# A change to a kernel

A Trainium2 kernel in Tile. Each change is traced through the code before it is run; then its result is given, and at the end why.

## The inputs

From the reference program:

~~~python
kernel_name = 'mk_seq_postln_d2_jaxref_r8_07a1cf'
~~~

The reference program's inputs, by name, type and shape:

~~~text
L0_attn_x: float32 [2, 1024, 128]
L0_attn_mask: bool [256, 256]
L0_attn_Wq: float32 [128, 128]
L0_attn_Wk: float32 [128, 128]
L0_attn_Wv: float32 [128, 128]
L0_attn_Wout: float32 [128, 128]
L0_ffn_wqkv: float32 [2, 128, 1536]
L0_ffn_q_scale: float32 [2, 64]
L0_ffn_k_scale: float32 [2, 64]
L0_ffn_wo: float32 [2, 512, 128]
L0_ffn_ln_g: float32 [2, 128]
L0_ffn_ln_b: float32 [2, 128]
L0_ffn_w1: float32 [2, 128, 682]
L0_ffn_b1: float32 [2, 682]
L0_ffn_w2: float32 [2, 341, 128]
L0_ffn_b2: float32 [2, 128]
L1_attn_Wq: float32 [2, 128, 128]
L1_attn_Wk: float32 [128, 128]
L1_attn_Wv: float32 [128, 128]
L1_attn_Wo: float32 [128, 256]
L1_ffn_gate_w: float32 [128, 8]
L1_ffn_fc_w: float32 [8, 128, 512]
L1_ffn_proj_w: float32 [8, 512, 128]
~~~

## The kernel

This version passes the check below. Parts that the changes do not touch are left out, as marked.

~~~python
from contextlib import ExitStack
import concourse.bass as bass
import concourse.tile as tile
from concourse import mybir
from concourse._compat import with_exitstack
F32 = mybir.dt.float32
AF = mybir.ActivationFunctionType
ALU = mybir.AluOpType
AX = mybir.AxisListType
P = 128
B = 2
T = 1024
D = 128
NBLK = 2
NT = 4
EPS = 1e-5
MASKED = -1.0e30
C_ID, C_SH, C_CARRY, C_BAND, C_BAND0, C_CAUSAL, C_REV, C_ONE = (
    0, 128, 256, 384, 512, 640, 768, 776,
)
C_TRI, C_ONES, C_REG, C_LE, C_CAP, C_J, C_DEST, C_DUMP = (
    777, 905, 1033, 1041, 1105, 1121, 1143, 1175,
)
E = 8
REGION = 32
ROWS = B * T
GROUPS = 4
SOON = 3
PARTS = (9, 8, 22)
TILES = sum(PARTS)
W = D + 16
C_ALL = C_DUMP + TILES
@with_exitstack
def transformer_kernel(ctx: ExitStack, tc: tile.TileContext, a, out):
    nc = tc.nc
    blocks = [(b, hf) for hf in range(NBLK) for b in range(B)]
    cp = ctx.enter_context(tc.tile_pool(name="const", bufs=1))
    xp = ctx.enter_context(tc.tile_pool(name="x", bufs=3))
    sp = ctx.enter_context(tc.tile_pool(name="small", bufs=3))
    cst = cp.tile([P, C_ALL], F32, name="cst")
    nc.sync.dma_start(cst[:, :C_BAND], a["cst"][:, :C_BAND])
    x = {}
    for b, hf in blocks:
        x[b, hf] = xp.tile([P, NT, D], F32, tag=f"x{b}{hf}", name=f"x0_{b}{hf}")
    for hf in range(NBLK):
# ... lines 46 to 48 left out
    wa = cp.tile([P, 4, D], F32, name="wa")
    for n, w in enumerate(("Wq", "Wk", "Wv", "Wout")):
        nc.scalar.dma_start(wa[:, n, :], a[w])
    for hf in range(NBLK):
# ... lines 53 to 64 left out
    neghalf = cp.tile([P, 1], F32, name="neghalf")
    nc.vector.memset(neghalf, -0.5)
    def transpose_tiles(ps, src, n):
        for i in range(n):
            nc.tensor.transpose(ps[:, i * P : (i + 1) * P], src(i), ident)
    def norm_tiles(n):
        return (
            sp.tile([P, n, 6], F32, tag="ln_st", name="ln_st"),
            sp.tile([P, n, 2], F32, tag="ln_mv", name="ln_mv"),
            sp.tile([P, n], F32, tag="ln_rs", name="ln_rs"),
        )
    def norm_stats(y, tiles, which):
        for i in which:
            nc.vector.bn_stats(tiles[0][:, i, :], y[:, i, :])
        for i in which:
            nc.vector.bn_aggr(tiles[1][:, i, :], tiles[0][:, i, :])
    def norm_power(tiles, n):
        _, mv, rs = tiles
        nc.gpsimd.tensor_scalar_add(rs, mv[:, :, 1], EPS)
        nc.gpsimd.tensor_tensor(rs, rs, neghalf.to_broadcast([P, n]), ALU.pow)
        return mv, rs
    def norm_factors(y, n):
        tiles = norm_tiles(n)
        norm_stats(y, tiles, range(n))
        return norm_power(tiles, n)
    def norm_apply(o, y, factors, which):
        mv, rs = factors
        for i in which:
            nc.vector.tensor_scalar(
                o[:, i, :], y[:, i, :], mv[:, i, 0:1], rs[:, i : i + 1], ALU.subtract, ALU.mult
            )
    AHEAD = 5
    def first_attention(pool, pool2, psm, loads, ws, tab):
        def ring(name):
            return psm.tile([P, 512], F32, tag="ring", bufs=8, name=name)
        UNITS, LATE = 16, 16 + AHEAD
        vps, kts = [], []
        for n in range(3):
            kt = pool.tile([P, T], F32, name=f"kTb{n}")
# ... lines 104 to 106 left out
        for n in range(4):
            qm = pool.tile([P, 512], F32, name=f"qm{n}")
            nc.vector.memset(qm, 0.0)
            qms.append(qm)
        for b in range(B):
            vp = pool.tile([P, 8, 16, 32], F32, name=f"vp{b}")
# ... lines 113 to 115 left out
        def heads(tile):
            return tile.rearrange("(h r) t -> h r t", r=32)
        def prepare_x(b, hf):
            if hf == 0:
                xTs[b] = pool2.tile([P, T], F32, tag="xT", name=f"xT{b}", bufs=1)
                zs[b] = pool2.tile([P, 8, D], F32, tag="z", name=f"z{b}", bufs=1)
                alls[b] = [
                    pool.tile([P, T], F32, tag=f"all{n}", name=f"all{n}{b}") for n in range(2)
                ]
            ps = ring("ps_xT")
            transpose_tiles(ps, lambda i: x[b, hf][:, i, :], 4)
            part = xTs[b][:, hf * 512 : (hf + 1) * 512]
            (nc.vector.tensor_copy if hf else nc.scalar.copy)(part, ps)
        def project(b, hf, n):
            ps = ring("ps_qk")
            part = slice(hf * 512, (hf + 1) * 512)
            nc.tensor.matmul(ps, wa[:, n, :], xTs[b][:, part], start=True, stop=True)
            if n == 0:
                nc.scalar.activation(alls[b][n][:, part], ps, AF.Copy, scale=8.0 ** -0.5)
            else:
                nc.vector.tensor_copy(alls[b][n][:, part], ps)
        def spread(u):
            b, g = divmod(u, 4)
            qa, qb = (qms[(2 * u + hf) % 4] for hf in range(2))
            for h in (1, 3, 0, 2):
                rows, to = slice(32 * g + 8 * h, 32 * g + 8 * h + 8), slice(32 * h, 32 * h + 8)
                nc.sync.dma_start(qa[to, :], alls[b][0][rows, :512])
                (nc.sync if u else nc.scalar).dma_start(kts[u % 3][to, :], alls[b][1][rows, :])
            for h in range(4):
                rows, to = slice(32 * g + 8 * h, 32 * g + 8 * h + 8), slice(32 * h, 32 * h + 8)
                nc.sync.dma_start(qb[to, :], alls[b][0][rows, 512:])
        def keep_q(m):
            qs[m] = pool2.tile([P, 512], F32, tag="q", name=f"q{m}", bufs=5)
            nc.gpsimd.tensor_copy(qs[m], qms[m % 4])
        def prepare_values(b, hf):
            ps = ring("ps_v")
            for i in range(4):
                t = hf * 4 + i
                nc.tensor.matmul(
                    ps[:, i * P : (i + 1) * P], xTs[b][:, t * P : (t + 1) * P], wa[:, 2, :],
                    start=True, stop=True,
                )
            nc.vector.tensor_copy(
                vps[b][:, hf * 4 : hf * 4 + 4, :, 0:8].rearrange("p t h d -> p (t h) d"),
                ps.rearrange("p (n d) -> p n d", d=8),
            )
        mxs, nms = {}, {}
        def max_score(m, h, j):
            q, k = qms[m % 4], kts[m // 2 % 3]
            if h == 0 and j == 0:
                mxs[m] = pool2.tile([P, 4, 4, 2], F32, tag="mx", name=f"mx{m}")
# ... lines 167 to 173 left out
            mx = mxs[m]
            return lambda: nc.vector.reduce_max(mx[:, head, qt, kh : kh + 1], s, axis=AX.X)
        def max_row(m):
            nm = pool2.tile([P, 16], F32, tag="nm", name=f"nm{m}")
            nc.vector.tensor_reduce(
                nm, mxs.pop(m).rearrange("p h t k -> p (h t) k"), AX.X, ALU.max, negate=True
            )
            nms[m] = nm
        def max_shift(m):
            ps = ring("ps_nm")
            nc.tensor.transpose(ps[:16, :P], nms.pop(m), ident)
            row = pool2.tile([16, P], F32, tag="row", name=f"row{m}")
            nc.scalar.copy(row, ps[:16, :P])
            nc.sync.dma_start(
                heads(qs[m])[:, 8:9, :].rearrange("h r (t c) -> h r t c", c=P), row
            )
        prs, avs = {}, {}
        def exp_score(m, h, j):
            q, k = qs[m], kts[m // 2 % 3]
            kt, head = h // 2, (h + 1) % 2 + 2 * j
            if h % 2 == 0 and j == 0:
                prs[m, kt] = pool2.tile([P, 4, 512], F32, tag="pr", name="pr", bufs=3)
            s = ring("s_exp")
            nc.tensor.matmul(
                s, k[32 * head : 32 * head + 32, kt * P : (kt + 1) * P],
                q[32 * head : 32 * head + 32, :], start=True, stop=True,
            )
            pr = prs[m, kt]
            return lambda: nc.scalar.activation(pr[:, head, :], s, AF.Exp)
        def values(m, kt, alone):
            g = m // 2 % 4
# ... lines 205 to 211 left out
            if kt == 0:
                avs[m] = pool2.tile([P, 512], F32, tag="av", name="av")
                (nc.vector.tensor_copy if alone else nc.scalar.copy)(avs[m], ps)
            elif alone:
                nc.vector.tensor_add(avs[m], avs[m], ps)
            else:
                part = pool2.tile([P, 512], F32, tag="avp", name="avp")
                nc.scalar.copy(part, ps)
                nc.gpsimd.tensor_add(avs[m], avs[m], part)
        def divide(m):
            b, g = divmod(m // 2, 4)
            qh = m % 2
            av = avs.pop(m)
            ps = ring("ps_av")
            transpose_tiles(ps, lambda i: av[:, i * P : (i + 1) * P], 4)
            psv = ps.rearrange("p (t h d) -> p t h d", t=4, h=4)
            rd = sp.tile([P, 4, 4], F32, tag="rd", name="rd")
# ... lines 229 to 237 left out
        def finish_z(b, hf):
            if hf == 0:
                zTs[b] = pool2.tile([P, T], F32, tag="xT", name=f"zT{b}", bufs=1)
            ps = ring("ps_zT")
            transpose_tiles(ps, lambda i: zs[b][:, hf * 4 + i, :], 4)
            nc.scalar.copy(zTs[b][:, hf * 512 : (hf + 1) * 512], ps)
        def finish_out(b, hf):
# ... lines 245 to 251 left out
            y = xp.tile([P, NT, D], F32, tag="y", bufs=2, name=f"y{b}{hf}")
# ... lines 253 to 256 left out
            xn = xp.tile([P, NT, D], F32, tag=f"x{b}{hf}", name=f"x1_{b}{hf}")
            finished[b, hf] = xn, y, norm_tiles(NT)
        def finish_stats(b, hf, which):
            xn, y, tiles = finished[b, hf]
            norm_stats(y, tiles, which)
            if which[-1] == NT - 1:
                finished[b, hf] = xn, y, norm_power(tiles, NT)
        def finish_norm(b, hf, which):
            xn, y, factors = finished[b, hf]
            norm_apply(xn, y, factors, which)
            x[b, hf] = xn
        also = {}
        def at(step, f, *args):
            also.setdefault(step, []).append((f, args))
        prepares = [(prepare_x, 0), (prepare_x, 1)]
        prepares += [(project, hf, n) for n, hf in ((1, 0), (1, 1), (0, 0), (0, 1))]
        for u in range(1, UNITS // 2):
            at(32 * u - 20, spread, u)
            for hf in range(2):
                at(32 * u - 4 + 2 * hf, keep_q, 2 * u + hf)
        for i, (f, *args) in enumerate(prepares):
            at(16 * 8 - 44 + 2 * i, f, 1, *args)
        for hf in range(2):
            at(16 * 8 + 4 + 2 * hf, prepare_values, 1, hf)
        for m in range(UNITS):
# ... lines 282 to 284 left out
            if m % 8 == 7:
# ... lines 286 to 289 left out
                pieces += [(finish_norm, hf, h) for hf in range(2) for h in halves]
                for i, (f, *args) in enumerate(pieces):
                    at(LATE + 16 * m + 23 + 4 * i, f, m // 8, *args)
        for i, load in enumerate(loads):
            at(24 + 2 * i, load)
        for t in range(8):
# ... lines 296 to 301 left out
        for hf in range(2):
            prepare_values(0, hf)
        LAG = 2
        due = [(LATE + 16 * m + 2 * kt + 1 + LAG, m, kt) for m in range(UNITS) for kt in range(8)]
        END, LAST = 16 * UNITS, LATE + 16 * UNITS
        t = 0
        while t < LAST or due or also:
            pairs = LATE - 1 > t or t > END
            scores = []
            for step in (t, t + 1) if pairs else (t,):
                m, h = divmod(step, 16)
                me, he = divmod(step - LATE, 16)
# ... lines 314 to 318 left out
            for consume in scores:
                consume()
            t += 2 if pairs else 1
            while due and due[0][0] < t:
                _, m, kt = due.pop(0)
# ... lines 324 to 328 left out
    HID = 341
    CH = [(0, 128), (128, 128), (256, 85)]
    def load_local(pool, layer, dma):
# ... lines 332 to 335 left out
        ):
            stays = layer == 1 and name not in ("wqkv", "wo", "sc")
            w[name] = (wl if stays else pool).tile(shape, F32, tag=f"{name}{layer}", name=f"{name}_{layer}")
        dma(w["wqkv"], a["wqkv"][layer])
        for n, s in enumerate(("q_scale", "k_scale")):
            row = a[s][layer : layer + 1, :]
            dma(w["sc"][:, 0, n, :], row.to_broadcast([P, 64]))
# ... lines 343 to 345 left out
        dma(w["w1"], a["w1"][layer])
        for c, (c0, m) in enumerate(CH):
            dma(w["w2"][:m, c, :], a["w2"][layer, c0 : c0 + m, :])
            for n in range(2):
# ... lines 350 to 357 left out
    def feed_forward(pool2, single, double, ws, x1s, lasts, mbufs=1, gbufs=2):
        ffs = {}
        def ff_shift(layer, b, hf):
# ... lines 361 to 368 left out
            else:
                lasts[layer, b] = xp.tile([P, 64], F32, tag="last", name="last", bufs=2)
                nc.gpsimd.tensor_copy(lasts[layer, b], x1[:, 3, 64:128])
            ffs[layer, b, hf] = {"sh": sh}
        def ff_stats(layer, b, hf):
            x1, sh = x1s[layer, b, hf], ffs[layer, b, hf]["sh"]
            h = pool2.tile([P, NT, D], F32, tag="h", name="h", bufs=2)
            nc.gpsimd.tensor_copy(h[:, :, 0:64], x1[:, :, 0:64])
            nc.vector.tensor_copy(h[:, :, 64:128], sh)
            tiles = norm_tiles(NT)
            norm_stats(h, tiles, range(NT))
            ffs[layer, b, hf] = {"h": h, "ln": tiles}
        def ff_power(layer, b, hf):
            f = ffs[layer, b, hf]
            f["ln"] = norm_power(f["ln"], NT)
        def ff_norm(layer, b, hf):
            f = ffs[layer, b, hf]
            norm_apply(f["h"], f["h"], f["ln"], range(NT))
        def ff_turn(layer, b, hf):
            f, w = ffs[layer, b, hf], ws[layer]
            ps = single("ps_hn")
            transpose_tiles(ps, lambda i: f["h"][:, i, :], NT)
            hnT = pool2.tile([P, 512], F32, tag="hnT", name="hnT", bufs=mbufs)
            nc.scalar.activation(hnT, ps, AF.Identity, scale=w["lng"], bias=w["lnb"])
            xb2 = pool2.tile([P, NT, D], F32, tag="xb2", name="xb2", bufs=2)
            nc.gpsimd.tensor_add(xb2, x1s[layer, b, hf], w["b2"].unsqueeze(1).to_broadcast([P, NT, D]))
            f["hnT"], f["xb2"], f["mts"] = hnT, xb2, []
        def ff_in(layer, b, hf, c):
# ... lines 397 to 404 left out
            gl = pool2.tile([P, 512], F32, tag="gl", name="gl", bufs=gbufs)
# ... lines 406 to 408 left out
        def ff_gate(layer, b, hf, c):
            f, w = ffs[layer, b, hf], ws[layer]
            m = CH[c][1]
            ps, gl = f["parts"].pop(c)
            mt = pool2.tile([P, 512], F32, tag=f"mt{c}", name=f"mt{c}", bufs=mbufs)
            nc.vector.scalar_tensor_tensor(
                mt[:m], ps[:m, :512], w["b1"][:m, 0, c : c + 1], gl[:m], ALU.add, ALU.mult
            )
            f["mts"].append(mt)
        def ff_out(layer, b, hf, which):
            f, w = ffs[layer, b, hf], ws[layer]
            ps = f["ps"] = single("ps_w2")
            for i in which:
                for c, (c0, m) in enumerate(CH):
                    nc.tensor.matmul(
                        ps[:, i * P : (i + 1) * P], f["mts"][c][:m, i * P : (i + 1) * P],
                        w["w2"][:m, c, :], start=(c == 0), stop=(c == 2),
                    )
        def ff_add(layer, b, hf, which):
            f = ffs[layer, b, hf]
            if which[0] == 0:
                f["x2"] = xp.tile([P, NT, D], F32, tag=f"x{b}{hf}", name=f"xf_{b}{hf}")
            part = slice(which[0], which[-1] + 1)
            nc.vector.tensor_add(
                f["x2"][:, part], f["ps"].rearrange("p (t d) -> p t d", d=D)[:, part], f["xb2"][:, part]
            )
            if which[-1] == NT - 1:
                x[b, hf] = ffs.pop((layer, b, hf))["x2"]
        return ff_shift, ff_stats, ff_power, ff_norm, ff_turn, ff_in, ff_gate, ff_out, ff_add
    def last_sum(x_in, b, hf):
        y = xp.tile([P, NT, D], F32, tag="y", bufs=2, name=f"yl{b}{hf}")
        nc.gpsimd.tensor_add(y, x[b, hf], x_in[b, hf])
        factors = norm_factors(y, NT)
        def normed():
            xn = xp.tile([P, NT, D], F32, tag=f"x{b}{hf}", name=f"x2_{b}{hf}")
            norm_apply(xn, y, factors, range(NT))
            x[b, hf] = xn
        return normed
    def scale_table(w, tab, t):
        nc.gpsimd.tensor_mul(tab[:, t], tab[:, t], w["sc"])
    def local_layers(pool, pool2, psl, ws, tab):
        def double(name):
            return psl.tile([P, 1024], F32, tag="d", bufs=3, name=name)
        def single(name):
            return psl.tile([P, 512], F32, tag="s", bufs=2, name=name)
        x_in = dict(x)
        tabls = [tab, pool.tile([P, 8, 2, 2, 64], F32, name="tab1")]
        nc.sync.dma_start(tabls[1], a["tab"].rearrange("(t p) a b d -> p t a b d", p=P))
        VB, VH = 6, 5
        vbufs, vhbufs = [], []
        for n in range(VB):
            v = pool.tile([P, 8, 65], F32, name=f"vb{n}")
            nc.gpsimd.memset(v[:, :, 64:65], 1.0)
            vbufs.append(v)
        for n in range(VH):
            vhbufs.append(pool.tile([P, 8, 65], F32, name=f"vh{n}"))
        N = 32
# ... lines 466 to 469 left out
        kcs = [pool.tile([P, 4, 64], F32, name=f"kc{b}") for b in range(B)]
        hTs, x1s, lasts, st = {}, {}, {}, [{} for _ in range(N)]
        def head(layer, b, hf):
            xb = x[b, hf]
            hT = pool2.tile([P, 513], F32, tag="hT", name="hT", bufs=3)
            ps = single("ps_hT")
            transpose_tiles(ps, lambda i: xb[:, i, :], NT)
            nc.scalar.copy(hT[0:64, 0:512], ps[0:64, :])
            nc.vector.tensor_copy(hT[64:128, 1:513], ps[64:128, :])
            if hf == 0:
                nc.gpsimd.memset(hT[64:128, 0:1], 0.0)
            else:
                nc.gpsimd.tensor_copy(hT[64:128, 0:1], hTs[layer, b, 0][64:128, 512:513])
            hTs[layer, b, hf] = hT
            x1s[layer, b, hf] = xp.tile([P, NT, D], F32, tag=f"x{b}{hf}", name=f"xl_{b}{hf}")
        ff_shift, ff_stats, ff_power, ff_norm, ff_turn, ff_in, ff_gate, ff_out, ff_add = feed_forward(
            pool2, single, double, ws, x1s, lasts
        )
        normed = {}
        def sum_up(b, hf):
            normed[b, hf] = last_sum(x_in, b, hf)
        def project(n):
            layer, b, t = tiles[n]
# ... lines 493 to 500 left out
            s["raw"] = pool2.tile([P, 1024], F32, tag="raw", name="raw", bufs=2)
            for k in (1, 0):
                nc.scalar.copy(s["raw"][:, k * 512 : (k + 1) * 512], ps[:, k * 512 : (k + 1) * 512])
        def rotate(n):
            layer, b, t = tiles[n]
            s = st[n]
            s["t1"] = pool2.tile([P, 2, 8, 64], F32, tag="t1", name="t1", bufs=3)
# ... lines 508 to 511 left out
            s["sq"] = pool2.tile([P, 1024], F32, tag="sq", name="sq", bufs=1)
            s["t2"] = pool2.tile([P, 2, 8, 64], F32, tag="t2", name="t2", bufs=2)
# ... lines 514 to 520 left out
        def squares(n):
            nc.scalar.activation(st[n]["sq"], st[n].pop("raw"), AF.Square)
        def project_v(n):
            layer, b, t = tiles[n]
            s = st[n]
            ps = single("ps_v2")
            nc.tensor.matmul(ps, s["hT"], ws[layer]["wqkv"][:, 1024:1536], start=True, stop=True)
            s["v"], s["vh"] = vbufs[n % VB], vhbufs[n % VH]
            s["v_ps"] = ps
        def keep_v(n):
            layer, b, t = tiles[n]
            s = st[n]
            nc.scalar.copy(s["v"][:, :, 0:64], s.pop("v_ps").rearrange("p (h d) -> p h d", d=64))
            if t:
                nc.sync.dma_start(s["vh"][0:64], st[n - 1 if t % NT else n - 5]["v"][64:128])
            else:
                nc.gpsimd.memset(s["vh"][0:64], 0.0)
            nc.sync.dma_start(s["vh"][64:128], s["v"][0:64])
        def factors(n):
            s = st[n]
            rn = s["rn"] = pool2.tile([P, 16], F32, tag="rn", name="rn", bufs=5)
            nc.vector.reduce_sum(rn, s.pop("sq").rearrange("p (h d) -> p h d", d=64), axis=AX.X)
            nc.vector.tensor_scalar_max(rn, rn, 1e-24)
            nc.gpsimd.tensor_tensor(rn, rn, neghalf.to_broadcast([P, 16]), ALU.pow)
        def rotate_sum(n):
            s = st[n]
            rot = s["rot"] = s["t1"].rearrange("p n h d -> p (n h d)")
            nc.vector.tensor_add(rot, rot, s.pop("t2").rearrange("p n h d -> p (n h d)"))
        def scale_k(n):
            s = st[n]
            k = s["t1"][:, 1]
            nc.gpsimd.tensor_mul(k, k, s["rn"][:, 8:16].unsqueeze(2).to_broadcast([P, 8, 64]))
        def transpose_qk(n):
            layer, b, t = tiles[n]
            s = st[n]
            ps = double("ps_rot")
            transpose_tiles(ps, lambda j: s["rot"][:, j * P : (j + 1) * P], 8)
            s["qT"] = pool2.tile([P, 4, P], F32, tag="qT2", name="qT2", bufs=1)
            kT = s["kT"]
            nc.scalar.copy(kT[:, :, 64:192], ps[:, 512:].rearrange("p (c k) -> p c k", c=4))
            nc.scalar.copy(s["qT"].rearrange("p c q -> p (c q)"), ps[:, :512])
        def keys_before(n):
            layer, b, t = tiles[n]
            kT = st[n]["kT"] = pool2.tile([P, 4, 192], F32, tag="kT2", name="kT2", bufs=4)
            if n and tiles[n - 1][2] == NT - 1:
                nc.gpsimd.tensor_copy(kcs[tiles[n - 1][1]], st[n - 1]["kT"][:, :, 128:192])
            if t == NT:
                nc.gpsimd.tensor_copy(kT[:, :, 0:64], kcs[b])
            elif t:
                nc.gpsimd.tensor_copy(kT[:, :, 0:64], st[n - 1]["kT"][:, :, 128:192])
            else:
                nc.gpsimd.memset(kT[:, :, 0:64], 0.0)
        def scores(n):
# ... lines 574 to 586 left out
            pm = s["pm"] = pool2.tile([P, 8, P], F32, tag="pm", name="pm", bufs=3)
            for r in range(2):
                nc.vector.tensor_add(
                    pm[:, 4 * r : 4 * r + 4, :], psv[:, r],
                    (band0 if t == 0 else band).unsqueeze(1).to_broadcast([P, 4, P]),
                )
            nb = s["nb"] = pool2.tile([P, 8], F32, tag="nb", name="nb", bufs=3)
# ... lines 594 to 598 left out
        def exps(n, ks):
            s = st[n]
            for k in ks:
                head = 2 * (k % 4) + k // 4
                nc.scalar.activation(
                    s["pm"][:, k, :], s["pm"][:, k, :], AF.Exp,
                    scale=s["rn"][:, head : head + 1], bias=s["nb"][:, k : k + 1],
                )
        def transpose_p(n):
            s = st[n]
            ps = double("ps_pT")
            transpose_tiles(ps, lambda k: s["pm"][:, k, :], 8)
            pT = s["pT"] = pool2.tile([P, 8, P], F32, tag="pT", name="pT", bufs=1)
            nc.scalar.copy(pT.rearrange("p n q -> p (n q)"), ps)
        def outputs(n):
            s = st[n]
            ps = s["po"] = double("ps_o")
            for r in range(2):
                for c in range(4):
                    for win in range(2):
                        nc.tensor.matmul(
                            ps[64 * win : 64 * win + 64, r * 512 + c * 65 : r * 512 + (c + 1) * 65],
                            s["pT"][:, 4 * r + c, 64 * win : 64 * win + 64],
                            s["v" if win else "vh"][:, 2 * c + r, :],
                            start=True, stop=True,
                        )
        def divide(n):
            s = st[n]
            po = s.pop("po").rearrange("p (r x) -> p r x", r=2)[:, :, :260].rearrange(
                "p r (c d) -> p r c d", d=65
            )
            rs = sp.tile([P, 2, 4], F32, tag="rs", name="rs", bufs=4)
            nc.vector.reciprocal(rs, po[:, :, :, 64])
            o = s["o"] = pool2.tile([P, 4, 2, 64], F32, tag="o", name="o", bufs=2)
            nc.vector.tensor_mul(
                o.rearrange("p c r d -> p r c d"), po[:, :, :, 0:64],
                rs.unsqueeze(3).to_broadcast([P, 2, 4, 64]),
            )
        def transpose_o(n):
            s = st[n]
            ps = single("ps_oT")
            transpose_tiles(ps, lambda c: s["o"][:, c].rearrange("p r d -> p (r d)"), 4)
            oT = s["oT"] = pool2.tile([P, 4, P], F32, tag="oT", name="oT", bufs=1)
            nc.scalar.copy(oT.rearrange("p c q -> p (c q)"), ps)
        def add_out(n):
            layer, b, t = tiles[n]
            s = st[n]
            ps = single("ps_wo")
            for c in range(4):
                nc.tensor.matmul(
                    ps[:, :D], s["oT"][:, c, :], ws[layer]["wo"][:, c, :], start=(c == 0), stop=(c == 3)
                )
            s["wo_ps"] = ps
        def add_x(n):
            layer, b, t = tiles[n]
            nc.vector.tensor_add(
                x1s[layer, b, t // NT][:, t % NT, :], st[n].pop("wo_ps")[:, :D],
                x_at[layer, b, t // NT][:, t % NT, :],
            )
        x_at = {(0, b, hf): x[b, hf] for b in range(B) for hf in range(NBLK)}
        early, turns, mid, post, gap, late = {}, {}, {}, {}, {}, {}
        def at(when, step, f, *args):
            when.setdefault(step, []).append((f, args))
        def do(when, step):
            for f, args in when.pop(step, ()):
                f(*args)
        def next_head(layer, b, hf):
            x_at[layer, b, hf] = x[b, hf]
            head(layer, b, hf)
        for k in range(7):
            block = layer, b, hf = k // 4, k % 2, k // 2 % 2
            ready = 4 * k + 9
            at(late, ready, ff_shift, *block)
            at(late, ready, ff_stats, *block)
            at(early, ready + 1, ff_power, *block)
            at(mid, ready + 1, ff_norm, *block)
            at(gap, ready + 1, ff_turn, *block)
            at(late, ready + 1, ff_in, *block, 0)
            at(early, ready + 2, ff_gate, *block, 0)
            at(turns, ready + 2, ff_in, *block, 1)
            at(mid, ready + 2, ff_gate, *block, 1)
            at(mid, ready + 2, ff_in, *block, 2)
            at(post, ready + 2, ff_gate, *block, 2)
            for n, half in enumerate(((0, 1), (2, 3))):
                at(turns, ready + 3 + n, ff_out, *block, half)
                at(mid, ready + 3 + n, ff_add, *block, half)
            if layer == 0:
                at(turns, ready + 5, next_head, 1, b, hf)
            else:
                at(late, ready + 4, sum_up, b, hf)
                if hf == 0:
                    at(early, ready + 5, lambda b, hf: normed[b, hf](), b, hf)
        for t in range(8):
            at(late, 4 + t, scale_table, ws[1], tabls[1], t)
        for k, (b, hf) in enumerate(blocks):
            if k:
                at(turns, 4 * k - 2, head, 0, b, hf)
            else:
                head(0, b, hf)
        def run(f, n, *args):
            if 0 <= n < N:
                f(n, *args)
        for step in range(N + 6):
# ... lines 702 to 705 left out
            run(add_x, step - 6)
            do(early, step)
            run(transpose_qk, step - 2)
            run(transpose_p, step - 4)
            do(turns, step)
            run(project, step)
            run(rotate, step)
            do(mid, step)
            run(scores, step - 2)
            do(post, step)
            run(exps, step - 3, range(4))
            run(transpose_o, step - 5)
            run(exps, step - 3, range(4, 8))
            run(outputs, step - 4)
            run(divide, step - 4)
            do(gap, step)
            run(squares, step)
            run(project_v, step)
            run(keep_v, step)
            run(add_out, step - 5)
            do(late, step)
        assert not early and not turns and not mid and not post and not gap and not late
        return normed[0, 1], x_in, x1s, lasts
    def second_attention(pool, pool2, poolf, single, double, route, wc, woc, cs, ws, left):
        N = 16
        tiles = [(b, t) for t in range(8) for b in range(B)]
        kTs = {b: pool.tile([P, T], F32, name=f"kTc{b}") for b in range(B)}
        vs = {b: pool.tile([P, 8, D], F32, name=f"vc{b}") for b in range(B)}
        xTs, ys, st = {}, {}, [{} for _ in range(N)]
        def head(b, hf):
            ps = single("ps_xTc")
            transpose_tiles(ps, lambda i: x[b, hf][:, i, :], NT)
            xTs[b, hf] = pool2.tile([P, 512], F32, tag="xTc", name="xTc", bufs=4)
            nc.scalar.copy(xTs[b, hf], ps)
            ys[b, hf] = pool2.tile([P, NT, D], F32, tag="yc", name=f"yc{b}{hf}", bufs=4)
        def project(n):
            b, t = tiles[n]
            hf, i = divmod(t, NT)
            ps = st[n]["ps"] = single("ps_qkv")
            nc.tensor.matmul(
                ps, xTs[b, hf][:, i * P : (i + 1) * P], wc, start=True, stop=True
            )
        def rotate(n):
# ... lines 749 to 752 left out
            t1 = pool2.tile([P, 3, 2, 64], F32, tag="t1c", name="t1c", bufs=2)
            t2 = pool2.tile([P, 3, 2, 64], F32, tag="t2c", name="t2c", bufs=2)
            for k, o in enumerate((t1, t2)):
                nc.vector.tensor_mul(
                    o.rearrange("p n s d -> p (n s) d"), q4,
# ... lines 758 to 760 left out
            rot = s["rot"] = pool2.tile([P, 3, 2, 64], F32, tag="rotc", name="rotc", bufs=2)
            nc.gpsimd.tensor_sub(rot[:, :, 0, :], t1[:, :, 0, :], t2[:, :, 1, :])
            nc.gpsimd.tensor_add(rot[:, :, 1, :], t1[:, :, 1, :], t2[:, :, 0, :])
        def transpose_qk(n):
            b, t = tiles[n]
            s = st[n]
            ps = single("ps_rotc")
            transpose_tiles(ps, lambda k: s["rot"][:, k].rearrange("p s d -> p (s d)"), 3)
            s["qT"] = pool2.tile([P, 2, P], F32, tag="qTc", name="qTc", bufs=3)
            nc.scalar.activation(
                s["qT"].rearrange("p n q -> p (n q)"), ps[:, :256], AF.Copy, scale=float(D) ** -0.5
            )
            nc.scalar.copy(kTs[b][:, t * P : (t + 1) * P], ps[:, 256:384])
# ... lines 774 to 786 left out
        def exps(n):
# ... lines 788 to 790 left out
            s["pc"] = pool2.tile([P, 2, T], F32, tag="pc", name="pc", bufs=2)
            s["sums"] = pool2.tile([P, 2], F32, tag="sumc", name="sumc", bufs=6)
            nmx = pool2.tile([P, 2], F32, tag="nmxc", name="nmxc", bufs=2)
            for k, ps in enumerate(s.pop("sc")):
                nc.vector.tensor_add(ps[:, n_k - P : n_k], ps[:, n_k - P : n_k], causal)
                nc.vector.tensor_reduce(nmx[:, k : k + 1], ps[:, :n_k], AX.X, ALU.max, negate=True)
# ... lines 797 to 800 left out
        def transpose_p(n):
            b, t = tiles[n]
            s = st[n]
            s["pT"] = pool2.tile([P, 8, 2, P], F32, tag="pTc", name="pTc", bufs=2)
            for k0 in range(0, t + 1, 2):
                k1 = min(k0 + 2, t + 1)
                ps = single("ps_pTc")
                transpose_tiles(
                    ps,
                    lambda j: s["pc"][:, j % 2, (k0 + j // 2) * P : (k0 + j // 2 + 1) * P],
                    2 * (k1 - k0),
                )
# ... lines 813 to 815 left out
        def outputs(n):
            b, t = tiles[n]
            s = st[n]
            ot = single("ps_oc")
            for kt in range(t + 1):
                nc.tensor.matmul(
                    ot[:, :256], vs[b][:, kt, :], s["pT"][:, kt].rearrange("p n q -> p (n q)"),
                    start=(kt == 0), stop=(kt == t),
                )
            s["oT"] = pool2.tile([P, 2, P], F32, tag="oTc", name="oTc", bufs=3)
            nc.scalar.copy(s["oT"].rearrange("p n q -> p (n q)"), ot[:, :256])
# ... lines 827 to 843 left out
        def run(f, n, *args):
            if 0 <= n < N:
                f(n, *args)
        def pair(f, p, *args):
            if 0 <= p < N // 2:
                f(p, *args)
        def group(f, g, *args):
            if 0 <= g < SOON:
                f(g, *args)
        norm_before, x_in, x1s, lasts = left
        ff_shift, ff_stats, ff_power, ff_norm, ff_turn, ff_in, ff_gate, ff_out, ff_add = feed_forward(
            poolf, single, double, ws, x1s, lasts, mbufs=2, gbufs=4
        )
        early, late, normed = {}, {}, {}
        def at(when, step, f, *args):
            when.setdefault(step, []).append((f, args))
        def do(when, step):
            for f, args in when.pop(step, ()):
                f(*args)
        def sum_up(b):
            normed[b] = last_sum(x_in, b, 1)
        block = (1, 1, 1)
        at(late, 0, ff_shift, *block)
        at(late, 0, ff_stats, *block)
        at(early, 1, norm_before)
        at(late, 0, ff_power, *block)
        at(early, 1, ff_norm, *block)
        at(late, 1, ff_turn, *block)
        at(late, 1, head, 0, 1)
        for c, step in enumerate((2, 2, 3)):
            at(late, step, ff_in, *block, c)
            at(early, step + 1, ff_gate, *block, c)
        at(late, 4, ff_out, *block, range(NT))
        at(early, 5, ff_add, *block, range(NT))
        at(late, 5, sum_up, 1)
        at(early, 6, lambda: normed[1]())
        at(late, 6, head, 1, 1)
        at(late, 1, route.lay_out)
        for b in range(B):
            head(b, 0)
        def one(step, run_experts):
# ... lines 885 to 889 left out
            run(transpose_qk, step - 1)
            do(early, step)
            if odd:
                pair(route.norm, p)
# ... lines 894 to 917 left out
            if not odd:
                pair(lambda p: route.stats(p, [ys[b, p // NT][:, p % NT, :] for b in range(B)]), p)
            if step == N + 2:
                route.table(1)
# ... lines 922 to 925 left out
            if odd and p % 2 and not end:
                group(route.choose, p // 2)
            do(late, step)
        def rest(run_experts):
            for step in range(FF_STEPS, N + 5):
                one(step, run_experts)
        FF_STEPS = 8
        for step in range(FF_STEPS):
            one(step, None)
        assert not early and not late
        return rest
    class Route:
        def __init__(self, pool, pool2, single, gate, xs):
            self.pool, self.pool2, self.single, self.gate, self.xs = pool, pool2, single, gate, xs
            self.base = pool.tile([P, E], F32, name="base")
            nc.vector.tensor_copy(self.base, cst[:, C_REG : C_REG + E])
            self.tabs = {}
            self.used = pool.tile([P, E + 1], F32, name="used")
# ... lines 944 to 947 left out
            self.oh = [pool.tile([P, 5, E], F32, name=f"oh{n}") for n in range(2)]
            for oh in self.oh:
                nc.gpsimd.memset(oh[:, 4, :], 0.0)
        def lay_out(self):
            for g in range(GROUPS):
                xe = self.st[g]["xe"] = self.pool.tile([P, 4, 2, W], F32, name=f"xe{g}")
                for k in range(2):
                    nc.gpsimd.memset(xe[:, :, k, D + 2 :], 1.0 - k)
                nc.gpsimd.tensor_copy(
                    xe[:, :, :, D + 1].rearrange("p n k -> p k n"),
                    cst[:, C_DEST : C_DEST + 32].rearrange("p (k n) -> p k n", k=2)[:, :, 4 * g : 4 * g + 4],
                )
        def stats(self, p, ys):
            s = self.pairs[p]
            s["ys"] = ys
            st6 = sp.tile([P, B, 6], F32, tag="r_st", name="r_st")
            mv = s["mv"] = sp.tile([P, B, 2], F32, tag="r_mv", name="r_mv")
            rs = s["rs"] = sp.tile([P, B], F32, tag="r_rs", name="r_rs")
            for b in range(B):
                nc.vector.bn_stats(st6[:, b, :], ys[b])
            for b in range(B):
                nc.vector.bn_aggr(mv[:, b, :], st6[:, b, :])
            nc.gpsimd.tensor_scalar_add(rs, mv[:, :, 1], EPS)
            nc.gpsimd.tensor_tensor(rs, rs, neghalf.to_broadcast([P, B]), ALU.pow)
        def norm(self, p):
            s = self.pairs[p]
            g, h = divmod(p, 2)
            s["xe"] = self.st[g]["xe"][:, 2 * h : 2 * h + 2]
            for b in range(B):
                nc.vector.tensor_scalar(
                    s["xe"][:, b, 0, :D], s["ys"][b], s["mv"][:, b, 0:1], s["rs"][:, b : b + 1],
                    ALU.subtract, ALU.mult,
                )
            nc.gpsimd.tensor_copy(s["xe"][:, :, 1, :D], s["xe"][:, :, 0, :D])
        def turn(self, p):
            s = self.pairs[p]
            ps = self.single("ps_xr")
            for b in range(B):
                nc.tensor.transpose(ps[:, b * P : (b + 1) * P], s["xe"][:, b, 0, :D], ident)
            s["xT"] = self.pool2.tile([P, B * P], F32, tag="xTr", name="xTr", bufs=2)
            nc.scalar.copy(s["xT"], ps[:, : B * P])
        def logits(self, p):
# ... lines 990 to 997 left out
            if h == 0:
                self.st[g]["lg"] = self.pool2.tile([P, 4, E], F32, tag="g_lg", name="g_lg", bufs=2)
# ... lines 1000 to 1002 left out
        def choose(self, g):
            s = self.st[g]
            rev = revidx.unsqueeze(1).to_broadcast([P, 4, E])
            def wide(v):
                return v.unsqueeze(2).to_broadcast([P, 4, E])
            rest = self.pool2.tile([P, 4, E], F32, tag="g_rest", name="g_rest", bufs=2)
            at = self.pool2.tile([P, 2, 4], F32, tag="g_at", name="g_at", bufs=2)
            ms = s["ms"] = self.pool2.tile([P, 2, 4], F32, tag="g_ms", name="g_ms", bufs=2)
            ohs = s["ohs"] = self.pool2.tile([P, 2, 4, E], F32, tag="g_ohs", name="g_ohs", bufs=2)
# ... lines 1012 to 1023 left out
            ex = s["ex"] = self.pool2.tile([P, 2, 4], F32, tag="g_ex", name="g_ex", bufs=2)
            nc.vector.tensor_sub(ex, ms, ms[:, 0:1].to_broadcast([P, 2, 4]))
        def ranks(self, g):
            s = self.st[g]
            nc.scalar.activation(s["ex"], s["ex"], AF.Exp)
            ps = self.single("ps_rank")
            oh = self.oh[g % 2].rearrange("p n e -> p (n e)")
            ones = cst[:, C_ONES : C_ONES + P]
            nc.tensor.matmul(ps[:, :40], cst[:, C_TRI : C_TRI + P], oh, start=True, stop=False)
            for n in range(1, 5):
                nc.tensor.matmul(
                    ps[:, 8 * n : 40], ones, oh[:, : 40 - 8 * n], start=False, stop=(n == 4)
                )
            s["rank"], s["count"] = ps[:, :32], ps[:, 32:40]
        def place(self, g):
            s = self.st[g]
            rk = self.pool2.tile([P, 4, E], F32, tag="g_rk", name="g_rk", bufs=2)
# ... lines 1041 to 1045 left out
            rows = self.pool2.tile([P, 2, 4, E], F32, tag="g_rows", name="g_rows", bufs=2)
            nc.vector.tensor_mul(rows, s["ohs"], rk.unsqueeze(1).to_broadcast([P, 2, 4, E]))
            row = s["row"] = self.pool2.tile([P, 2, 4], F32, tag="g_row", name="g_row", bufs=2)
            nc.vector.reduce_sum(row, rows, axis=AX.X)
            idx = s["idx"] = self.pool2.tile([P, 2, 4], mybir.dt.int32, tag="g_idx", name="g_idx", bufs=4)
            sm = self.pool2.tile([P, 4], F32, tag="g_sm", name="g_sm", bufs=2)
# ... lines 1052 to 1057 left out
        def scatter(self, g, n):
            s = self.st[g]
            for _ in range(1):
                for k in range(2):
# ... lines 1062 to 1066 left out
                    ))
                    for part in range(g - 1):
                        tc.declare_no_dep(i, group=f"part {part}", reason="other rows")
                    tc.add_to_no_dep_group(f"put {g}", i)
        def const(self, c, *n):
            v = cst[:, c : c + n[0] * (n[1] if len(n) > 1 else 1)]
            return v.rearrange("p (a b) -> p a b", a=n[0]) if len(n) > 1 else v
        def tile(self, shape, name):
            return self.pool.tile(shape, F32, name=name)
        def tiles_above(self, name, more):
            v = nc.vector
            n = self.tile([P, E], f"{name}_n")
            v.scalar_tensor_tensor(n, self.base, -float(more), self.const(C_REG, E), ALU.add, ALU.subtract)
            over = self.tile([P, E, 16], f"{name}_over")
            v.tensor_tensor(
                over, n.unsqueeze(2).to_broadcast([P, E, 16]),
                self.const(C_CAP, 16).unsqueeze(1).to_broadcast([P, E, 16]), ALU.is_gt,
            )
            v.reduce_sum(n, over, axis=AX.X)
            return n
        def ends(self, name, n):
            v = nc.vector
            upto = self.tile([P, E, E], f"{name}_upto")
            v.tensor_mul(upto, self.const(C_LE, E, E), n.unsqueeze(1).to_broadcast([P, E, E]))
            end = self.tile([P, E], f"{name}_end")
            v.reduce_sum(end, upto, axis=AX.X)
            return end
        def listed(self, name, number, end, step, start):
            v = nc.vector
            past = self.tile([P, number, E], f"{name}_past")
# ... lines 1097 to 1101 left out
            to = self.tile([P, number], f"{name}_to")
            v.reduce_sum(to, past, axis=AX.X)
            v.scalar_tensor_tensor(to, to, start, self.const(C_J, number), ALU.add, ALU.add)
            tab = self.pool.tile([P, number], mybir.dt.int32, name=f"{name}_tab")
            v.tensor_scalar(tab, to, float(E * REGION - 1), 0.0, ALU.min, ALU.add)
            return tab
        def table(self, part):
            v = nc.vector
            last = part == len(PARTS) - 1
            name, number = f"t{part}", PARTS[part]
            used = self.used[:, :E]
            n = self.tiles_above(name, 0 if last else P - 1)
            v.tensor_sub(n, n, used)
            end = self.ends(name, n)
            step = self.tile([P, E], f"{name}_step")
            v.tensor_sub(step, self.used[:, 1:], used)
            v.scalar_tensor_tensor(step, step, float(REGION), n, ALU.add, ALU.subtract)
            self.tabs[part] = self.listed(name, number, end, step, self.used[:, 0:1])
            if not last:
                v.tensor_sub(end, n, end)
# ... lines 1122 to 1124 left out
    def apart(group, inst):
        i = inst.ins
        tc.declare_no_dep(i, group=group, reason="disjoint rows")
        tc.add_to_no_dep_group(group, i)
        return i
    def experts(pool2, pool3, single, double, route, ew, xs, yr):
# ... lines 1131 to 1133 left out
        BUFS = 8
        def load(j):
            s = st[j]
            s["x"] = pool2.tile([P, W], F32, tag="xj", name="xj", bufs=BUFS)
            s["w"] = pool2.tile([P, 1024], F32, tag="wj", name="wj", bufs=BUFS)
            part = 0 if j < PARTS[0] else 1 if j < PARTS[0] + PARTS[1] else 2
            n = j - sum(PARTS[:part])
            tab = route.tabs[part][0:1, n : n + 1]
            at = nc.values_load(
                tab, engines=[mybir.EngineType.SP], min_val=0, max_val=E * REGION - 1,
# ... lines 1144 to 1148 left out
            i = nc.sync.dma_start(s["x"], xst[bass.ds(at, 1)].rearrange("o p c -> (o p) c")).ins
            for g in range(part + 2, GROUPS):
                tc.declare_no_dep(i, group=f"put {g}", reason="full without it")
            tc.add_to_no_dep_group(f"part {part}", i)
        def turn(j):
            s = st[j]
            ps = single("ps_xj")
            nc.tensor.transpose(ps[:, :P], s["x"][:, :D], ident)
            s["xT"] = pool2.tile([P, P], F32, tag="xTj", name="xTj", bufs=4)
            nc.vector.tensor_copy(s["xT"], ps[:, :P])
            no = s["no"] = sp.tile([P, 1], F32, tag="no", name="no", bufs=6)
# ... lines 1160 to 1164 left out
            s["own"] = pool2.tile([P, D], F32, tag="own", name="own", bufs=4)
            nc.scalar.activation(s["own"], s["x"][:, :D], AF.Identity, scale=s["x"][:, D + 2 : D + 3])
        def up(j):
            s = st[j]
            ps = double("ps_fc")
            for f in range(4):
                nc.tensor.matmul(
                    ps[:, f * P : (f + 1) * P], s["w"][:, f * P : (f + 1) * P], s["xT"],
                    start=True, stop=True,
                )
            s["g"] = pool2.tile([P, 512], F32, tag="gj", name="gj", bufs=3)
            nc.scalar.activation(s["g"], ps[:, :512], AF.Gelu)
        def down(j):
# ... lines 1178 to 1184 left out
            y = pool2.tile([P, D], F32, tag="yj", name="yj", bufs=6)
# ... lines 1186 to 1188 left out
            to = sp.tile([P, 1], mybir.dt.int32, tag="to", name="to", bufs=6)
# ... lines 1190 to 1193 left out
        def begin(n):
            for j in range(n, n + BUFS):
                load(j)
        def run_all(n):
            if n == 0:
                begin(n)
            elif n == 1:
                turn(0)
                turn(1)
            else:
                for k in range(TILES + 1):
                    for f, j in ((up, k), (turn, k + 2), (down, k - 1), (load, k - 1 + BUFS)):
# ... lines 1206 to 1228 left out
        def finish():
            parts = {}
            for b in range(B):
                both = pool3.tile([P, 2, T], F32, tag="pc", name="part", bufs=2)
# ... lines 1233 to 1240 left out
            def end(b, hf):
                y = parts[b, hf, 0]
                mv, rs = facts[b, hf]
                shift = sp.tile([P, NT], F32, tag="shift", name="shift")
                nc.vector.scalar_tensor_tensor(shift, mv[:, :, 0], -1.0, rs, ALU.mult, ALU.mult)
                for i in range(NT):
                    nc.scalar.activation(
                        y[:, i, :], y[:, i, :], AF.Identity, bias=shift[:, i : i + 1], scale=rs[:, i : i + 1]
                    )
                nc.sync.dma_start(
                    out[b, hf * 512 : (hf + 1) * 512].rearrange("(t p) d -> p t d", p=P), y
                )
# ... lines 1253 to 1261 left out
    wl = ctx.enter_context(tc.tile_pool(name="wl", bufs=1))
    loads = []
    def later(*args):
        loads.append(lambda: nc.sync.dma_start(*args))
    wlocal = tc.tile_pool(name="wlocal", bufs=1)
    wlp = wlocal.__enter__()
    ws = [load_local(wlp, 0, later)]
    tab = wlp.tile([P, 8, 2, 2, 64], F32, name="tab")
    later(tab, a["tab"].rearrange("(t p) a b d -> p t a b d", p=P))
    wc = wl.tile([P, 512], F32, name="wc")
    later(wc, a["wc"])
    cs = wl.tile([P, 8, 2, 64], F32, name="cs")
    later(cs, a["cs"].rearrange("(t p) s d -> p t s d", p=P))
    woc = wl.tile([P, 2, D], F32, name="woc")
    later(woc, a["woc"].rearrange("(n p) d -> p n d", p=P))
    gate = wl.tile([P, 8], F32, name="gate")
    later(gate, a["gate_w"])
    ws.append(load_local(wlp, 1, later))
    dr = ctx.enter_context(tc.tile_pool(name="dr", bufs=1, space=bass.MemoryType.DRAM))
    xs = dr.tile([E * REGION * P, W], F32, name="xs")
    yr = dr.tile([1 + 2 * ROWS + TILES * P, D], F32, name="yr")
    ew = dr.tile([E * P, 1024], F32, name="ew")
    def later_too(*args):
        loads.append(lambda: nc.scalar.dma_start(*args))
    zero = cp.tile([P, W], F32, name="zero")
# ... lines 1287 to 1297 left out
    with (
        tc.tile_pool(name="a1", bufs=1) as p1, tc.tile_pool(name="a2", bufs=2) as p2,
        tc.tile_pool(name="psm", bufs=1, space=bass.MemoryType.PSUM) as psm,
# ... lines 1301 to 1303 left out
    with (
        tc.tile_pool(name="l1", bufs=1) as p1, tc.tile_pool(name="l2", bufs=1) as p2,
        tc.tile_pool(name="psl", bufs=1, space=bass.MemoryType.PSUM) as psl,
# ... lines 1307 to 1310 left out
    with (
        tc.tile_pool(name="c1", bufs=1) as p1, tc.tile_pool(name="c2", bufs=1) as p2,
        tc.tile_pool(name="psc", bufs=1, space=bass.MemoryType.PSUM) as psc,
        tc.manual_schedule(engines=ordered | {mybir.EngineType.Pool, mybir.EngineType.SP}),
    ):
        def double(name):
            return psc.tile([P, 1024], F32, tag="d", bufs=2, name=name)
        def single(name):
            return psc.tile([P, 512], F32, tag="s", bufs=4, name=name)
        route = Route(p1, p2, single, gate, xs)
        with tc.tile_pool(name="cf", bufs=1) as pf:
            rest = second_attention(p1, p2, pf, single, double, route, wc, woc, cs, ws, left)
        with tc.tile_pool(name="ce", bufs=1) as pe:
# ... lines 1324 to 1355 left out
    half = np.arange(0, 64, 2, dtype=f)
# ... lines 1357 to 1369 left out
_PLAIN = {
# ... lines 1371 to 1376 left out
def kernel(**inputs):
# ... lines 1378 to 1380 left out
    data = {k: np.asarray(inputs[name]) for k, name in _PLAIN.items()}
# ... lines 1382 to 1391 left out
    for k, v in data.items():
        v = np.ascontiguousarray(v)
        arrays[f"in_{k}"] = v
        aps[k] = nc.dram_tensor(f"in_{k}", v.shape, mybir.dt.from_np(v.dtype), kind="ExternalInput").ap()
    out = nc.dram_tensor("out", (B, T, D), F32, kind="ExternalOutput").ap()
# ... lines 1397 to 1401 left out
~~~

## The check

Each version is built for the chip and then run in the instruction-level simulator with its race detector on. The run must end, and the outputs must be finite and agree with the reference within bounds. A version can fail by a data race, a semaphore race, a deadlock, NaN or inf, wrong values, a read of memory that it has not written, or a refusal by the build. The simulator fills memory that was never written with NaN and refuses most reads of bytes that still belong to an earlier tile. Tile gives a tile its slot at its first write; tiles of one tag take their slots in the order in which the code first writes them, while other ready work may be reordered; a deadlock over slots is found when the kernel is built.

## Change 1, to the kernel above

~~~diff
--- before.py
+++ after.py
@@ -671,23 +671,24 @@
             at(late, ready, ff_shift, *block)
             at(late, ready, ff_stats, *block)
             at(early, ready + 1, ff_power, *block)
-            at(mid, ready + 1, ff_norm, *block)
-            at(gap, ready + 1, ff_turn, *block)
-            at(late, ready + 1, ff_in, *block, 0)
-            at(early, ready + 2, ff_gate, *block, 0)
-            at(turns, ready + 2, ff_in, *block, 1)
-            at(mid, ready + 2, ff_gate, *block, 1)
-            at(mid, ready + 2, ff_in, *block, 2)
-            at(post, ready + 2, ff_gate, *block, 2)
+            at(gap, ready + 1, ff_norm, *block)
+            at(late, ready + 1, ff_turn, *block)
+            at(late, ready + 2, ff_in, *block, 0)
+            at(early, ready + 3, ff_gate, *block, 0)
+            at(turns, ready + 3, ff_in, *block, 1)
+            at(mid, ready + 3, ff_gate, *block, 1)
+            at(mid, ready + 3, ff_in, *block, 2)
+            at(post, ready + 3, ff_gate, *block, 2)
             for n, half in enumerate(((0, 1), (2, 3))):
-                at(turns, ready + 3 + n, ff_out, *block, half)
-                at(mid, ready + 3 + n, ff_add, *block, half)
+                step = ready + 4 + (n if k < 6 else 0)
+                at(turns, step, ff_out, *block, half)
+                at(mid, step, ff_add, *block, half)
             if layer == 0:
-                at(turns, ready + 5, next_head, 1, b, hf)
+                at(turns, ready + 6, next_head, 1, b, hf)
             else:
-                at(late, ready + 4, sum_up, b, hf)
+                at(late, step, sum_up, b, hf)
                 if hf == 0:
-                    at(early, ready + 5, lambda b, hf: normed[b, hf](), b, hf)
+                    at(early, step + 1, lambda b, hf: normed[b, hf](), b, hf)
         for t in range(8):
             at(late, 4 + t, scale_table, ws[1], tabls[1], t)
         for k, (b, hf) in enumerate(blocks):
~~~

### Trace

1. The diff, hunk by hunk.
   - `ff_norm` goes from mid to gap of ready+1, and `ff_turn` from gap to late of ready+1. They touch `h`, PSUM tag "s" (`ps_hn`), `hnT` and `xb2`.
   - `ff_in` and `ff_gate` for c = 0, 1, 2 each move one step later. They touch `gl`, `mt0..2` and the PSUM tile that `f["parts"]` holds.
   - `ff_out`/`ff_add` go from ready+3+n to `step = ready + 4 + (n if k < 6 else 0)`. They touch PSUM tag "s" (`ps_w2`), `f["ps"]`, `x2` and `xb2`.
   - `next_head` goes from ready+5 to ready+6, touching `hT` and `ps_hT`.
   - `sum_up` goes to late of `step` after the inner loop, and the normed lambda to early of step+1. They touch `y` and the x tags.

2. Do the new steps still come after their producers? `ready = 4 * k + 9`. Block k holds tiles 4k..4k+3, and `run(add_x, step - 6)` handles tile 4k+3 at step 4k+9, before late. So stats at late of ready see all of x1. Then come power early ready+1, norm gap ready+1, turn late ready+1, `ff_in` 0 late ready+2, gate 0 early ready+3, `ff_in` 1 in turns, gate 1 and `ff_in` 2 in mid, gate 2 in post, and `ff_out` in turns of ready+4. Each follows its producer in the code, and the step body runs early, turns, mid, post, gap, late in that order.

3. Is the x for layer 1 ready in time? For k=0 the second `ff_add` runs mid of step 14 and `next_head` runs turns of step 15. Tile 16 is projected at step 16. For k=3, `ff_add` ends at mid 26, head is at turns 27, and tile 28 is projected at 28. The entry `x[b, hf]` is set by `if which[-1] == NT - 1:` before each head. In order throughout.

4. Do the single-buffer tags still fit? Block k+1 begins at ready+4.
   - Its `hnT` is allocated late of ready+5. Block k reads `hnT` last in `ff_in` at ready+3, if the unseen body of `ff_in` reads it as expected.
   - Its `mt0` is written early of ready+7. Block k's last `ff_out` is at ready+5.
   - `xb2` has two slots. Block k's last use is mid of ready+5, before the next block's write in late of ready+5.
   - `h` has two slots and dies in `ff_turn` of ready+1.

   No slot cycle appears here.

5. Could PSUM tag "s" (bufs=2) stall for ever? In late of ready+1, `add_out` has just taken one slot for `wo_ps`, read by `add_x` at the top of the next step. `ff_turn` takes the other for `ps_hn`, which `nc.scalar.activation(hnT, ps, ...)` evacuates at once. `ps_v2` was evacuated by `keep_v` earlier in the same step. Everything that frees the slots sits before the next claimant or depends on nothing after it. The double ring keeps the relative order of `ff_in`, gates, `project` and `scores`, shifted by a whole step, so the same number of "d" tiles is live at each place.

6. Does the schedule drain before the assert? The last k is 6: ready = 33, `step` = 37 for both n. `for step in range(N + 6)` runs to 37. `sum_up` goes to late 37 and hf is 1, so no lambda is added. For k=5: ready = 29, the last `step` is 34, `sum_up` late 34, the lambda early 35. For k=4: 30 and 31. All dictionaries empty, and `normed[0, 1]` exists at the return.

7. Now `ff_out`/`ff_add` for ordinary k, for instance k=0. Turns 13: `ps = f["ps"] = single("ps_w2")` gives tile A, and columns 0..255 are written for `which` (0, 1). Mid 13: `ff_add` reads `f["ps"]...[:, part]` with part = 0:2, that is columns 0..255 of A. Turns 14: tile B replaces it in `f["ps"]`, columns 256..511 written; mid 14 reads 2:4 of B. Each half reads what it wrote. The middle trip k=3 does the same at steps 25 and 26.

8. What happens for k=6, where both halves share step 37? `at` appends, and `do(turns, 37)` runs all of turns before `do(mid, 37)`:
   - `ff_out(1, 0, 1, (0, 1))`: `f["ps"]` = tile A, matmuls write A columns 0..255.
   - `ff_out(1, 0, 1, (2, 3))`: a second `single("ps_w2")`, so `f["ps"]` = tile B, matmuls write B columns 256..511 only.
   - mid: `ff_add` with `which` (0, 1) takes part = slice(0, 2) of `f["ps"]`, which is now B, hence B columns 0..255.
   - mid: `ff_add` with (2, 3) reads B columns 256..511, correctly.

   Nothing writes B columns 0..255. `for i in which:` covers only 2 and 3 there, and `start=True` clears bits, not data: the Trainium skill's page "PSUM — Partial Sum Buffer" says unwritten bytes of the zero region keep their old data. Tile A is written and never read.

9. Could an earlier owner make those bytes legal? The "s" slot under B was held by earlier tiles such as `ps_wo` or `ps_oT`. Those bytes belong to another tile, and the simulator refuses a read of them. The two slots A and B can both be granted, since `add_x(31)` at the top of step 37 frees the last `wo_ps`. A has no reader, so its release waits on its matmuls only. So the run reaches the bad read rather than stopping on slots.

10. Remaining places. In `sum_up` at late 37, `x[0, 1]` is set by the second `ff_add` at mid 37, so the name is present. `y` has two slots and `sum_up` calls are at 30, 34 and 37; earlier y tiles are consumed at 31 and 35. The block (1,1,1) in `second_attention` passes `range(NT)` in one `ff_out` and one `ff_add`, so it has no such overwrite of `f["ps"]`.

11. Weighing. The timing moves for k=0..5 hold. For k=6 the Python dictionary entry `f["ps"]` is overwritten before the first `ff_add`, on every schedule, and the Vector add then reads half a PSUM bank that this tile never wrote. No slot deadlock was found ahead of it, and the dependencies on B order the add after B's matmuls, so a race is not what is met. The forecast is a refused read of another tile's stale bytes; wrong values for x2 of (b=0, hf=1) would be the result only if the read were let through.

Verdict before the run: it reads memory that it has not written, or goes out of bounds (chance of passing: 3 in 100).

### Result

The version read memory that it had not written, or went out of bounds.

~~~text
RuntimeError: Attempt to read data for psum tensor ps_w2_9303 (id: 1521) accessed memory that's potentially conflicting with
  - ps_sh_9102 (line 453, id: 1504)
  - ps_wo_9290 (line 453, id: 1519)
~~~

## Trying a fix

Step 8 found the fault. The refused tile `ps_w2_9303` (id 1521) is its tile B; the earlier owners are `ps_sh_9102` (1504) and `ps_wo_9290` (1519). For k=6 one `ff_out` must fill the tile that one `ff_add` reads, as block (1, 1, 1) already does.

~~~diff
--- before.py
+++ after.py
@@ -680,6 +680,6 @@
             at(mid, ready + 3, ff_in, *block, 2)
             at(post, ready + 3, ff_gate, *block, 2)
-            for n, half in enumerate(((0, 1), (2, 3))):
-                step = ready + 4 + (n if k < 6 else 0)
+            for n, half in enumerate(((0, 1), (2, 3)) if k < 6 else (range(NT),)):
+                step = ready + 4 + n
                 at(turns, step, ff_out, *block, half)
                 at(mid, step, ff_add, *block, half)
~~~

For k=6 the only trip has n=0, so step 37 gets one `ps_w2` with all 512 columns written and one add that reads them and sets `x[0, 1]`. The steps for k below 6 stay as in the change, `sum_up` still lands at late 37, and one tile fewer is claimed. What remains is a second fault that the run stopped too early to show, such as a race in the shifted stages; none appears in the printed lines. Chance of passing: 90 in 100.

The patched version passed the check.

The patched version passed, so one `ff_out` and one `ff_add` at step 37 are enough; it was not run on a chip. This cures the fault and adds no order: in the change both adds of k=6 already stood after both `ff_out` calls in the code. It gives up only the split into halves there, and the shifted stages stay. Another place to mend, not tried, would be `ff_out`, keeping the first half's tile for the second where both halves share a step.

## Why change 1 failed

The rule is in the code: `ps = f["ps"] = single("ps_w2")` runs on every `ff_out` call, so one dictionary entry names only the newest tile. In the kernel before the change, the halves stood on steps ready+3 and ready+4, so each `ff_add` came before the next `ff_out`.

A chip would be harmed (not run): unwritten PSUM bytes keep old data, as the Trainium skill's PSUM page states, so two of the four token tiles of x2 for that block would be computed from stale data.

The trace in hindsight. The forecast before the run of the change was right, and step 8 decided it. Step 9 had named `ps_wo` as a likely earlier owner, which the message bears out; `ps_sh` is allocated in a left-out line.

The result settles the doubt in steps 5 and 9 whether slots would stall first: the program was built and reached the read. Step 4 rested on the left-out body of `ff_in` for the last `hnT` read. Step 5's claim about live "d" tiles was not counted and rested on left-out parts of `ff_in` and `scores`. The patched version keeps the other timing moves and passed, so neither point failed the check.

To carry over. When a schedule change lets a producer's second call come before the consumer of its first, on one step or across steps, check whether the handle between them (here `f["ps"]`) is overwritten by the second call before the first consumer reads it.
